# A change to a kernel

A Trainium2 kernel in raw Bass. Each change is traced through the code before it is run; then its result is given, and at the end why.

## The inputs

From the reference program:

~~~python
kernel_name = 'mk_recurrent_d1_jaxref_r4_1a93d0'
~~~

The reference program's inputs, by name, type and shape:

~~~text
L0_attn_x: float32 [8, 1024, 256]
L0_attn_w_down_q: float32 [128, 256]
L0_attn_w_down_kv: float32 [128, 256]
L0_attn_w_up_q: float32 [1024, 128]
L0_attn_w_up_k: float32 [1024, 128]
L0_attn_w_up_v: float32 [1024, 128]
L0_attn_w_out: float32 [256, 1024]
L0_attn_ln_scale: float32 [256]
L0_attn_ln_bias: float32 [256]
L0_ffn_router_w: float32 [8, 256]
L0_ffn_w1: float32 [8, 256, 1024]
L0_ffn_w2: float32 [8, 1024, 256]
~~~

## The kernel

This version passes the check below. Parts that the changes do not touch are left out, as marked.

~~~python
from contextlib import ExitStack
import numpy as np
import concourse.bass as bass
from concourse import mybir
F32, F32R, I32 = mybir.dt.float32, mybir.dt.float32r, mybir.dt.int32
ALU, ACT, AX = mybir.AluOpType, mybir.ActivationFunctionType, mybir.AxisListType
P = 128
NBATCH, S, D = 8, 1024, 256
H, DH, DL = 16, 64, 128
NE, FF = 8, 1024
NTOK = NBATCH * S
NT = NTOK // P
TB = S // P
KD = D // P
HALF = 512
NH2 = S // HALF
HP = H // 2
NPAIR = NBATCH * HP
KT = S // P
# ... lines 20 to 28 stand in the diff
SCALE = 1.0 / 8.0
READY = 2
BEFORE_W10 = 7936
BEFORE_W11 = 25344
class At:
    def __init__(self, base, off):
        self.base, self.off, self.u = base, off, off % 2
    def n(self, k=1, add=0):
        return self.base * (2 * k) + (self.off * k + add)
    def same(self, k, add=0):
# ... lines 39 to 44 stand in the diff
def wait_apart(eng, sem, value, own):
    wait(eng, sem, value)
    eng.sem_inc(own, 1)
class Phase:
    def __init__(self, nc, ctx, tag):
        self.nc, self.ctx, self.tag = nc, ctx, tag
    def sb(self, name, shape, dt=F32):
        return self.ctx.enter_context(self.nc.sbuf_tensor(f"{self.tag}_{name}", shape, dt))
    def ps(self, name, shape):
        return self.ctx.enter_context(self.nc.psum_tensor(f"{self.tag}_{name}", shape, F32))
    def sem(self, name):
        return self.ctx.enter_context(self.nc.semaphore(f"{self.tag}_{name}"))
    def block(self):
        return self.ctx.enter_context(self.nc.Block())
def project_parts(nc, ctx, io, scr, keep):
    with ExitStack() as tiles:
        ph = Phase(nc, tiles, "pj")
        sb, ps, sem = ph.sb, ph.ps, Phase(nc, ctx, "pj").sem
# ... lines 63 to 73 left out
        hT = [sb(f"hT{k}", [P, KD, S], F32R) for k in range(2)]
# ... lines 75 to 102 left out
        s_x = [sem(f"x{u}") for u in range(2)]
# ... lines 104 to 110 left out
        s_hs, s_hv, s_hr, s_hx = (sem(n) for n in ("hs", "hv", "hr", "hx"))
        STEPS = 12
        halves = [slice(f * TB // 2, (f + 1) * TB // 2) for f in range(2)]
        last = At(0, NBATCH - 1)
# ... lines 115 to 118 left out
        PASSES = ((0, 0), (0, 1), (1, 0))
        def count(a, k, add=0):
# ... lines 121 to 223 left out
        def vector(e, fill_top):
# ... lines 225 to 283 left out
            def two_best(a):
                tiles, cols = bass.ds(a.n(TB), TB), bass.ds(a.n(TB * NE), TB * NE)
                done = [0]
                def then(ins):
                    done[0] += 1
                    ins.then_inc(s_top, 1)
                    e.wait_ge(s_top, a.n(STEPS, done[0]))
                def wide(x):
                    return x.unsqueeze(2).broadcast_to((P, TB, NE))
                row = keep["logits"][:, cols].rearrange("p (t e) -> p t e", e=NE)
# ... lines 294 to 308 left out
                then(e.tensor_tensor(out=early["both"][:, cols].rearrange("p (t e) -> p t e", e=NE), in0=chosen[0], in1=chosen[1], op=ALU.add))
# ... lines 310 to 418 left out
        def tensor(e):
# ... lines 420 to 442 left out
            def value(a, t):
# ... lines 444 to 446 left out
                for cs, ws in PASSES:
                    for n in range(NH2):
                        cols = slice(n * HALF, (n + 1) * HALF)
                        mm = e.matmul(out[:, cols], cpt[a.u][:, 1, cs, t * P:(t + 1) * P], wv[ws][:, cols], start=(cs + ws == 0), stop=(cs == 1))
                mm.then_inc(s_pa, 1)
            def down(a):
                e.wait_ge(s_hh, a.n(2, 2))
                e.wait_ge(s_wlow, 2)
                for j, item in ((1, CKV), (0, CQ)):
                    out = fill(a, item)
                    for hs, ws in PASSES:
                        if hs == 1:
                            e.wait_ge(s_hl, a.n(2, 2))
                        for k in range(KD):
                            for n in range(NH2):
                                cols = slice(n * HALF, (n + 1) * HALF)
# ... lines 463 to 491 left out
def route_parts(nc, ctx, keep, pj):
    with ExitStack() as tiles:
        ph = Phase(nc, tiles, "rt")
        sb, sem = ph.sb, Phase(nc, ctx, "rt").sem
        early = pj["early"]
        below = sb("below", [P, 5 * TB * D + KD * S + 3 * NT * NE])
        C = NT * NE
        grp, part, tri, ones, newe = (early[n] for n in ("grp", "part", "tri", "ones", "newe"))
        m = [early[f"m{k}"] for k in range(2)]
        def by_expert(x):
            return x.rearrange("p (t e) -> p t e", e=NE)
# ... lines 503 to 520 stand in the diff
            e.wait_ge(s_dif, 1)
            e.activation(p2[:, :], dif[:, :], ACT.Exp).then_inc(s_exp, 1)
        def tensor(e, pt, pp):
            pj["chosen"](e)
            pj["emptied"](e)
            for n in range(2):
                e.matmul(pt[:, sides[n]], ones[:, :], early["both"][:, sides[n]], start=True, stop=True).then_inc(s_mm, 1)
                yield
            for n in range(2):
                e.matmul(pp[:, sides[n]], tri[:, :], early["both"][:, sides[n]], start=True, stop=True).then_inc(s_mm, 1)
                yield
        def vector(e, pt, pp):
            done = [0]
            def then(ins):
                done[0] += 1
                ins.then_inc(s_v, 1)
                e.wait_ge(s_v, done[0])
# ... lines 538 to 545 left out
            def floor(dst, src, n):
                then(e.tensor_scalar(dst, src, 1.0 / n, -(n - 1) / (2.0 * n), ALU.mult, ALU.add))
                then(e.tensor_scalar(dst, dst, WHOLE, None, ALU.add))
            yield
            e.tensor_tensor(out=dif[:, :], in0=m[1][:, :], in1=m[0][:, :], op=ALU.subtract).then_inc(s_dif, 1)
            then(e.tensor_tensor(out=cum[:, :, :], in0=cum[:, :, :], in1=tot[:, :, :], op=ALU.subtract))
            yield
            e.wait_ge(s_mm, 4)
# ... lines 554 to 573 stand in the diff
            for k in range(2):
                e.tensor_reduce(out=rk[:, :, k], in_=ranks_of[k], axis=AX.X, op=ALU.add).then_inc(s_mul, 1)
            yield
            for k in range(2):
# ... lines 578 to 587 stand in the diff
            e.wait_ge(s_exp, 1)
            then(e.tensor_scalar(kept, rk, float(CAP), None, ALU.is_lt))
            then(e.tensor_scalar(den[:, :], p2[:, :], 1.0, None, ALU.add))
            then(e.reciprocal(keep["mix"][:, :, 0], den[:, :]))
            then(e.tensor_tensor(out=keep["mix"][:, :, 1], in0=p2[:, :], in1=keep["mix"][:, :, 0], op=ALU.mult))
            e.tensor_tensor(out=keep["mix"][:, :, 0:2], in0=keep["mix"][:, :, 0:2], in1=kept, op=ALU.mult)
        def counted(e):
# ... lines 595 to 605 stand in the diff
        sb, ps, sem = ph.sb, ph.ps, Phase(nc, ctx, "at").sem
        NG = 8
        UNITS = NH2 * KT
        NSLOT_Q = S // P
        QB = HALF // P
        rows = [slice(0, DH), slice(DH, P)]
        bank = [slice(n * HALF, (n + 1) * HALF) for n in range(NH2)]
        PASSES = ((0, 0), (0, 1), (1, 0))
# ... lines 614 to 635 left out
        ones, osb, den, denc, recc, rec, oT = (bridge[n] for n in ("ones", "osb", "den", "denc", "recc", "rec", "oT"))
# ... lines 637 to 652 left out
        s_lo, s_fold, s_step, s_far, s_x, s_y = (sem(n) for n in ("lo", "fold", "step", "far", "x", "y"))
        s_pos = [sem(f"pos{h}") for h in range(2)]
# ... lines 655 to 659 left out
        s_one = [sem(f"one{n}") for n in range(NH2)]
        s_kept = sem("kept")
        s_rec = [sem(f"rec{n}") for n in range(NH2)]
# ... lines 663 to 669 stand in the diff
        def rotated(e, j, x):
            if isinstance(j.n(), int) and j.n() == 0:
                e.wait_ge(s_prod[x], 3)
# ... lines 673 to 690 left out
        def first_loads(e):
            for x in (Q, K):
                e.dma_start(c[x][:, :, :].bitcast(F32), scr["c"][0, x, :, :, :]).then_inc(s_ld[x][0], 16)
# ... lines 694 to 703 left out
        def sync(e, pj_value, pj_compressed, ex_sync):
# ... lines 705 to 764 left out
            def body(i, prev, ahead):
                if ahead == 1:
                    e.wait_ge(s_scat, 32 * NPAIR)
                    ex_sync["slots"](e)
                one = i.next(1)
                older = prev and not (isinstance(i.n(), int) and i.n() < 2)
                if ahead >= 3:
                    load(i.next(3), Q)
                max_row(i, 5, 1)
                max_row(i, 6, 0)
                if older:
                    each(prev.next(-1), 0)
                max_row(i, 6, 1)
                max_row(i, 7, 0)
                max_row(i, 7, 1)
                if older:
                    each(prev.next(-1), 1)
                if ahead:
                    load_v(one)
                    max_row(one, 0, 0)
                    max_row(one, 0, 1)
                    max_row(one, 1, 0)
                if ahead >= 3:
                    load(i.next(3), K)
                if ahead:
                    max_row(one, 1, 1)
                    max_row(one, 2, 0)
                if prev:
                    spread(prev, (0, 1))
                if ahead:
                    max_row(one, 2, 1)
                    for k in (3, 4):
                        for h in range(2):
                            max_row(one, k, h)
                    max_row(one, 5, 0)
                if prev:
                    if older:
                        store(prev.next(-1))
                    gather(prev, (0, 1))
# ... lines 804 to 817 left out
        def gpsimd(e):
# ... lines 819 to 830 left out
            def place(i):
# ... lines 832 to 842 left out
            def body(i, prev, ahead):
                if prev:
                    add_sums(prev, 1)
                if ahead:
                    add_sent(i, 0)
                if ahead >= 2:
                    add_swapped(i.next(2), Q)
                if ahead:
                    add_sums(i, 0)
                if ahead >= 2:
                    add_swapped(i.next(2), K)
                if ahead:
                    add_sent(i, 1)
                n = i.n()
                if isinstance(n, int):
                    for d in {2: (-2, -1, 0), NPAIR - 5: (0, 1), NPAIR - 4: (1, 2, 3)}.get(n, ()):
                        place(i.next(d))
                else:
                    place(i)
            def prologue():
                for x in (Q, K):
                    e.wait_ge(s_ld[x][0], 32)
                    whole = w[x][0][:, :, :].bitcast(F32).rearrange("p l (m o) -> p l m o", o=2)
# ... lines 866 to 878 left out
        def vector(e, ex_vector):
# ... lines 880 to 980 left out
            def body(i, prev, ahead):
                one, two = i.next(1), i.next(2)
                older = prev and not (isinstance(i.n(), int) and i.n() < 2)
                more, most = ahead >= 1, ahead >= 2
                for g in range(NG):
                    if g < 3 or more:
                        maximum(*(slot_of(i, g - 1) if g else (i, 5)), 1, s_x)
                    if g == 0 and more:
                        fold(one)
                    if g == 0 and not prev:
                        next(choice)
                    if g == 1 and more:
                        key_steps(one)
                    if g == 3 and most:
                        turn_cos(two, Q)
                    if g == 5 and most:
                        turn_sin(two, K)
                    if g == 7 and more:
                        low(one, K)
                    early, late = additions(i, prev, g)
                    for added in early:
                        add_keys(*added)
                    if g < 2 or more:
                        maximum(*slot_of(i, g), 0, s_y)
                    for added in late:
                        add_keys(*added)
                    if not ahead and g in (3, 7):
                        add_kept(i, g // 4)
                    if g == 2 and more:
                        low(one, Q)
                    if g == 3 and most:
                        turn_sin(two, Q)
                    if g == 4 and older:
                        normalise(prev.next(-1), 0)
                    if g == 4 and most:
                        turn_cos(two, K)
                    if g == 7 and prev:
                        recip(prev)
                    if g == 7 and older:
# ... lines 1020 to 1026 stand in the diff
            def tail(i):
                for n, k in ((1, KT - 2), (1, KT - 1)):
                    add_keys(i, n, k)
                for n in range(NH2):
                    normalise(i.next(-1), n)
                recip(i, slice(0, 1))
            run(e, prologue, body, tail)
# ... lines 1034 to 1041 left out
        def scalar(e, pj_value, ex_scalar):
            def exps(i, u):
                k, n = u % KT, u // KT
                e.wait_ge(s_st, i.n(UNITS, u + 1))
                wait(e, s_pv, i.n(UNITS, u - KT + 1))
# ... lines 1047 to 1115 left out
            def body(i, prev, ahead):
                one, two, three = (i.next(d) for d in (1, 2, 3))
                more = ahead >= 1
                for g in range(NG):
                    if g == 1 and not prev:
# ... lines 1121 to 1128 stand in the diff
                        gain(*slot_of(i, g), 0, s_x)
                    if g == 1 and prev:
                        out_copy(prev, 1)
# ... lines 1132 to 1168 left out
        def tensor(e, pj_value, ex_tensor):
# ... lines 1170 to 1190 left out
            def project_row(j, x, n, k, h, dst):
                ws, cs = PASSES[k]
# ... lines 1193 to 1324 left out
            def body(i, prev, ahead):
# ... lines 1326 to 1404 left out
def expert_parts(nc, ctx, bridge, io, scr, keep, seam):
    with ExitStack() as tiles:
        ph = Phase(nc, tiles, "ex")
        sb, ps, sem = ph.sb, ph.ps, Phase(nc, ctx, "ex").sem
        HL, LAG = 2, 4
        NQ = NF // 2
        W = KD * FF
        PASSES = ((0, 0), (0, 1), (1, 0))
# ... lines 1413 to 1416 left out
        slots, rows, half, xg = (bridge[n] for n in ("slots", "rows", "half", "xg"))
        w1, w2, hT = [None, None], [None, None], [None, None]
        w1[0] = sb("w10", [P, HL, NF, KD, P], F32R)
        w2[0] = sb("w20", [P, HL, NF, D], F32R)
        out = [sb(f"out{q}", [P, GT, D]) for q in range(2)]
        xT = [sb(f"xT{q}", [P, HL, KD, GP], F32R) for q in range(2)]
        hs = sb("hs", [P, NF, GP])
        hT[0] = sb("hT0", [P, HL, NF, GP], F32R)
        w1[1] = sb("w11", [P, HL, NF, KD, P], F32R)
        w2[1] = sb("w21", [P, HL, NF, D], F32R)
        hT[1] = sb("hT1", [P, HL, NF, GP], F32R)
        phid = ps("h", [P, NQ, HALF])
        ptr = ps("tr", [P, KD, HALF])
        po = ps("o", [P, GT, HALF])
        s_w1, s_w2, s_x, s_os = ([sem(f"{n}{q}") for q in range(2)] for n in ("w1", "w2", "x", "os"))
        s_rows = sem("rows")
        s_slots, s_tr, s_xh, s_xT, s_h, s_silu, s_hT, s_o, s_oe = (sem(n) for n in ("slots", "tr", "xh", "xT", "h", "act", "hT", "o", "oe"))
# ... lines 1434 to 1437 left out
        def half2(tile, k):
            return tile[:, k * (NF * D // 2):(k + 1) * (NF * D // 2)]
        def w1_half(q, s, k):
            return half1(w1[q][:, s, :, :, :].rearrange("p f k m -> p (f k m)"), k)
        def w2_half(q, s, k):
            return half2(w2[q][:, s, :, :].rearrange("p f d -> p (f d)"), k)
        def groups(e, body, after=None):
            for g in range(3):
# ... lines 1446 to 1454 stand in the diff
        def load_slots(e):
            e.dma_start(slots[:, :], scr["table"].rearrange("(p n) o -> p (n o)", p=P)).then_inc(s_slots, 16)
        def sync(e):
            e.wait_ge(s_w2l, 2 * (GROUPS - 1))
            e.dma_start(wraw, io["woT"].rearrange("(r p) d -> p r d", p=P)).then_inc(s_wo, 16)
            for k in range(2, 4):
                e.dma_start(seam["raw1"][:, :, (k - 2) * 2 * P:(k - 1) * 2 * P],
                            scr["o"].rearrange("(b r) p s -> b p r s", r=HP)[0, :, :, k * 2 * P:(k + 1) * 2 * P]).then_inc(seam["o"][k], 16)
            e.wait_ge(s_w2l, 2 * GROUPS)
            for k in range(2):
                e.dma_start(stage[0][:, :].rearrange("p (r s) -> p r s", r=HP)[:, :, k * 2 * P:(k + 1) * 2 * P],
                            scr["o"].rearrange("(b r) p s -> b p r s", r=HP)[0, :, :, k * 2 * P:(k + 1) * 2 * P]).then_inc(seam["o"][k], 16)
# ... lines 1467 to 1473 left out
            for k in range(2):
                e.wait_ge(seam["ol"], 2 * k + 2)
                e.dma_start(stage[0][:, :].rearrange("p (r s) -> p r s", r=HP)[:, :, k * 2 * P:(k + 1) * 2 * P],
                            scr["o"].rearrange("(b r) p s -> b p r s", r=HP)[1, :, :, k * 2 * P:(k + 1) * 2 * P]).then_inc(seam["o"][k], 16)
            for k in range(2):
                e.wait_ge(seam["x"][k], 16)
# ... lines 1480 to 1492 stand in the diff
                if g >= LAG:
                    scatter(g - LAG)
                if g >= 2:
                    e.wait_ge(s_w1l, 2 * (g - 1))
                weights(g, io["w1"], raw1[q], s_w1[q])
                if g == 0:
# ... lines 1499 to 1514 stand in the diff
                e.tensor_tensor(out=w1_half(a.u, 1, k), in0=half1(raw1[a.u], k), in1=w1_half(a.u, 0, k).bitcast(F32), op=ALU.subtract).then_inc(s_w1l, 1)
            def low2(a, k):
                e.wait_ge(s_w2h, a.n(2, k + 1))
                e.tensor_tensor(out=w2_half(a.u, 1, k), in0=half2(raw2[a.u], k), in1=w2_half(a.u, 0, k).bitcast(F32), op=ALU.subtract).then_inc(s_w2l, 1)
# ... lines 1519 to 1527 stand in the diff
            first = At(0, 0)
            if g == 0:
                e.wait_ge(s_slots, 16)
                e.tensor_scalar(half[:, :], slots[:, :], float(2 * NTOK - 1), 0.5, ALU.min, ALU.mult).then_inc(s_rows, 1)
                e.wait_ge(s_rows, 1)
                e.tensor_scalar(half[:, :], half[:, :], -0.25, WHOLE, ALU.add, ALU.add).then_inc(s_rows, 1)
                e.wait_ge(s_rows, 2)
                e.tensor_scalar(rows[:, :], half[:, :], -WHOLE, None, ALU.add).then_inc(s_rows, 1)
# ... lines 1536 to 1543 left out
                low2(first, 1)
        def vector(e, after):
            low1, low2, turned = vector_steps(e)
# ... lines 1547 to 1557 stand in the diff
                    turned(one)
                low1(one, 0)
                for j in range(NQ):
                    hidden(a, j)
                if not first:
                    turned(one)
                low1(one, 1)
                if not first:
                    outputs(a.next(-1))
                low2(one, 0)
                low2(one, 1)
# ... lines 1569 to 1572 left out
            e.tensor_tensor(out=wo[1][:, :, :], in0=wraw, in1=wo[0][:, :, :].bitcast(F32), op=ALU.subtract).then_inc(s_wl, 1)
# ... lines 1574 to 1576 left out
            def low(q):
                src, hi, lo = first_piece(q)
                e.wait_ge(seam["oh"], q + 1)
                e.tensor_tensor(out=lo, in0=src, in1=hi.bitcast(F32), op=ALU.subtract).then_inc(seam["ol"], 1)
            for q in range(TB // 2):
# ... lines 1582 to 1588 stand in the diff
            for q in range(TB // 2, TB):
                low(q)
        def scalar_steps(e):
            def high1(a, k):
                if k == 0:
                    e.wait_ge(s_w1[a.u], a.same(16, 16))
                    wait(e, s_h, a.n(NQ, -NQ))
                e.activation(w1_half(a.u, 0, k), half1(raw1[a.u], k), ACT.Copy).then_inc(s_w1h, 1)
            def high2(a, k):
                if k == 0:
                    e.wait_ge(s_w2[a.u], a.same(16, 16))
                    wait(e, s_o, a.n(1, -1))
# ... lines 1601 to 1608 left out
        def scalar(e):
            high1, high2 = scalar_steps(e)
            def silu(a, j):
                fs = slice(2 * j, 2 * j + 2)
                e.wait_ge(s_h, a.n(NQ, j + 1))
# ... lines 1614 to 1621 stand in the diff
                for j in range(NQ):
                    silu(a, j)
                high1(one, 1)
                high2(one, 0)
                high2(one, 1)
            groups(e, body)
# ... lines 1628 to 1630 left out
            for j in range(NQ):
                silu(At(0, GROUPS - 1), j)
            e.wait_ge(s_h, NQ * (GROUPS - 1))
            for q in range(TB):
                if q == TB // 2:
                    e.wait_ge(s_o, GROUPS - 1)
                e.wait_ge(seam["o"][q // 2], 16)
# ... lines 1638 to 1646 stand in the diff
        def tensor(e, after, emptied):
            def hidden(a, after=None):
                q = a.u
                e.wait_ge(s_xT, a.n(1, 1))
                for j in range(NQ):
                    if j % 2 == 0:
                        e.wait_ge(s_w1l, a.n(2, j // 2 + 1))
                    wait(e, s_silu, a.n(2 * NQ, 2 * j + 2 - 2 * NQ))
# ... lines 1655 to 1661 stand in the diff
                        after()
# ... lines 1663 to 1669 stand in the diff
                        if c == 0 and f % (NF // 2) == 0:
                            e.wait_ge(s_w2l, a.n(2, f // (NF // 2) + 1))
                        for hh, ws in PASSES:
                            mm = e.matmul(po[:, c, 0:D], hT[q][:, hh, f, c * P:(c + 1) * P], w2[q][:, ws, f, :],
                                          start=(hh + ws + f == 0), stop=(hh == 1 and f == NF - 1))
# ... lines 1675 to 1677 left out
            def body(a):
                first = isinstance(a.base, int) and a.off == 0
                if first:
                    turn(e, a.next(1))
                hidden(a, after if first else None)
                if not first:
                    turn(e, a.next(1))
                if first:
                    emptied()
                else:
                    down(a.next(-1))
# ... lines 1689 to 1694 left out
            e.wait_ge(s_silu, 2 * NQ * GROUPS)
# ... lines 1696 to 1704 left out
                "slots": load_slots, "vector_early": vector_early, "scalar_early": scalar_early, "tensor_early": lambda e: turn(e, At(0, 0))}
def main_phase(nc, sems, io, scr, keep, below, seam, pj, rt):
    with ExitStack() as ctx:
        sb = Phase(nc, ctx, "mid").sb
        bridge = {
            "oT": [sb(f"oT{u}", [P, S]) for u in range(2)],
            "osb": [[sb(f"osb{n}{u}", [P, HALF]) for u in range(2)] for n in range(NH2)],
            "den": [sb(f"den{n}", [P, HALF]) for n in range(NH2)],
            "ones": sb("ones", [P, 32]),
            "denc": sb("denc", [P, 2, NH2, HALF // P]),
            "recc": sb("recc", [P, 2, NH2, HALF // P]),
            "rec": [sb(f"rec{n}", [P, HALF]) for n in range(NH2)],
            "slots": sb("slots", [P, NSLOT // P], I32),
# ... lines 1718 to 1724 stand in the diff
        blk = Phase(nc, ctx, "mid").block()
        @blk.sync
        def _(e):
            value, compressed = pj["sync"](e, at["first_loads"])
            at["sync"](e, value, compressed, {"slots": ex["slots"]})
            ex["sync"](e)
        @blk.gpsimd
        def _(e):
# ... lines 1733 to 1736 left out
        def _(e):
# ... lines 1738 to 1741 left out
        def _(e):
# ... lines 1743 to 1746 left out
        def _(e):
# ... lines 1748 to 1750 left out
def combine_phase(nc, io, scr, keep, seam):
    with ExitStack() as ctx:
        ph = Phase(nc, ctx, "cb")
        sb, sem = ph.sb, ph.sem
        CT = TB // 2
        LEAD = TB - 2
        PASSES = ((0, 0), (0, 1), (1, 0))
# ... lines 1758 to 1766 left out
        sb("fit", [P, BEFORE_W10 - HP * CT * P - TB * D - (NX + 2) * D - 8 * TB])
        sb("w10_space", [P, HP, CT * P])
        eo = [sb(f"eo{u}", [P, TB, 2, D]) for u in range(2)]
# ... lines 1770 to 1774 left out
        s_oh, s_ol = (sem(n) for n in ("oh", "ol"))
        s_pj, s_att, s_mix, s_silu, s_mul, s_res, s_xn, s_g2 = (sem(n) for n in ("pj", "att", "mix", "silu", "mul", "res", "xn", "g2"))
# ... lines 1777 to 1782 left out
        def piece(q):
            k, pairs, cols = q // CT, slice(q % 2 * (HP // 2), (q % 2 + 1) * (HP // 2)), slice(q % CT // 2 * 2 * P, (q % CT // 2 + 1) * 2 * P)
# ... lines 1785 to 1791 left out
        def _(e):
            half = [slice(k * CT, (k + 1) * CT) for k in range(2)]
            def load_o(a, k):
                cols = slice(k * 2 * P, (k + 1) * 2 * P)
# ... lines 1796 to 1828 left out
                            scr["eo"].rearrange("(b t p k) d -> b p t (k d)", t=TB, p=P, k=2)[0, :, tiles, :]).then_inc(landed, 16)
# ... lines 1830 to 1847 left out
        def _(e):
# ... lines 1849 to 1904 left out
        def _(e):
            def high(a, q):
# ... lines 1907 to 1909 left out
                src, hi, _ = piece(q)
# ... lines 1911 to 1937 left out
        def _(e):
            def tile(a, t, first):
                w, cols = t // CT, slice(t % CT * P, (t % CT + 1) * P)
# ... lines 1941 to 1957 left out
def build(nc, io):
    with ExitStack() as ctx:
        def scratch(name, shape, dt=F32):
            return nc.dram_tensor(f"scr_{name}", shape, dt, kind="Internal").ap()
        scr = {
# ... lines 1963 to 1971 left out
        def sb(name, shape, dt=F32):
            return ctx.enter_context(nc.sbuf_tensor(f"keep_{name}", shape, dt))
        keep = {
# ... lines 1975 to 1979 left out
            "widx": sb("widx", [P, GROUPS], I32),
            "apart": ctx.enter_context(nc.semaphore("keep_apart")),
# ... lines 1982 to 1984 left out
        rt = route_parts(nc, sems, keep, pj)
        with ExitStack() as front:
            def asb(name, shape, dt=F32):
                return front.enter_context(nc.sbuf_tensor(f"at_{name}", shape, dt))
# ... lines 1989 to 1995 left out
        with ExitStack() as late:
            seam = {
                "stage": [late.enter_context(nc.sbuf_tensor(f"seam_stage{q}", [P, KD * FF + NF * D], F32)) for q in range(2)],
                "wo": [late.enter_context(nc.sbuf_tensor(f"seam_wo{w}", [P, HP, D], F32R)) for w in range(2)],
                "o": [late.enter_context(nc.semaphore(f"seam_o{k}")) for k in range(4)],
                "x": [late.enter_context(nc.semaphore(f"seam_x{k}")) for k in range(2)],
                "oh": late.enter_context(nc.semaphore("seam_oh")),
                "ol": late.enter_context(nc.semaphore("seam_ol")),
            }
            with ExitStack() as tiles:
                def over(name, dt=F32R):
                    return tiles.enter_context(nc.sbuf_tensor(f"seam_{name}", [P, HP, TB // 2 * P], dt))
                seam["raw1"] = over("raw1", F32)
                tiles.enter_context(nc.sbuf_tensor("seam_fit0", [P, BEFORE_W10 - HP * TB // 2 * P], F32))
                first_weights = over("oT11")
                tiles.enter_context(nc.sbuf_tensor("seam_fit1", [P, BEFORE_W11 - BEFORE_W10 - HP * TB // 2 * P], F32))
                seam["pj"] = [tiles.enter_context(nc.psum_tensor(f"seam_pj{t}", [P, HALF], F32)) for t in range(TB)]
                seam["oT"] = [[over("oT00"), over("oT01")], [over("oT10"), first_weights]]
            main_phase(nc, sems, io, scr, keep, below, seam, pj, rt)
            combine_phase(nc, io, scr, keep, seam)
def shape_constants():
# ... lines 2017 to 2021 left out
    signed = sin.T[dim // 2] * np.where(dim % 2 == 0, -1.0, 1.0).astype(np.float32)[:, None]
    e = np.tile(np.arange(NE, dtype=np.float32), TB)
    return {
        "cos": np.ascontiguousarray(cos.T[dim // 2]),
        "sin": np.ascontiguousarray(signed),
        "sin_other": np.ascontiguousarray(signed[np.arange(P) ^ 1]),
# ... lines 2028 to 2034 stand in the diff
    }
def kernel(**inputs):
    import concourse.bacc as bacc
    from concourse.bass_utils import run_bass_kernel_spmd
    a = {k: np.asarray(v) for k, v in inputs.items()}
# ... lines 2040 to 2062 left out
~~~

## The check

Each version is built for the chip and then run in the instruction-level simulator with its race detector on. The run must end, and the outputs must be finite and agree with the reference within bounds. A version can fail by a data race, a semaphore race, a deadlock, NaN or inf, wrong values, a read of memory that it has not written, or a refusal by the build. The simulator fills memory that was never written with NaN and refuses most reads of bytes that still belong to an earlier tile.

## Change 1, to the kernel above

~~~diff
--- before.py
+++ after.py
@@ -20,9 +20,13 @@
 CAP = int(1.25 * NTOK * 2 / NE) + 1
 GT = 2
 GP = GT * P
-GROUPS = (NTOK * 2 + NE * (GP - 1)) // GP
+HALVES = NE - 1
+TILES = NTOK * 2 // P + HALVES
+FULL = (TILES - HALVES) // GT
+GROUPS = FULL + HALVES
+SINGLE = GROUPS - 2 * HALVES
 NF = FF // P
-NSLOT = GROUPS * GP
+NSLOT = TILES * P
 EPS = 1e-5
 FAR = float(1 << 20)
 WHOLE = float(3 << 22)
@@ -39,6 +43,22 @@
         return self.base * k + ((self.off // 2) * k + add)
     def next(self, d):
         return At(self.base, self.off + d)
+def is_single(g):
+    return g >= SINGLE and (g - SINGLE) % 2 == 0
+def tiles_of(g):
+    return 1 if is_single(g) else GT
+def group_column(g):
+    behind = sum(is_single(x) for x in range(g))
+    return FULL + behind if is_single(g) else g - behind
+def tile_column(g):
+    n = group_column(g)
+    return GT * n if n < FULL else GT * FULL + n - FULL
+def width(a):
+    return tiles_of(a.n()) if isinstance(a.n(), int) else GT
+def moved(a):
+    if isinstance(a.n(), int):
+        return 16 * sum(tiles_of(g) for g in range(a.u, a.n(), 2))
+    return a.same(16 * GT)
 def wait(eng, sem, value):
     if not (isinstance(value, int) and value <= 0):
         eng.wait_ge(sem, value)
@@ -503,18 +523,19 @@
         rank = by_expert(sb("rank", [P, C])[:, :])
         oh = [by_expert(early[f"oh{k}"][:, :]) for k in range(2)]
         tot, cum = sb("tot", [P, NE, NT]), sb("cum", [P, NE, NT])
-        sb("half_space", [P, C])
-        first_rows = by_expert(sb("first_rows", [P, C])[:, :])
-        sb("den_space", [P, C])
-        second_rows = by_expert(sb("second_rows", [P, C])[:, :])
+        sb("osb_space", [P, 2 * C])
+        moves = by_expert(sb("moves", [P, C])[:, :])
+        place = by_expert(sb("place", [P, C])[:, :])
         ranks_of = [by_expert(early["both"][:, :]), rank]
-        rows_of = [first_rows, second_rows]
-        sb("ones_space", [P, 32])
-        past, who = sb("past", [P, GROUPS, NE - 1]), sb("who", [P, GROUPS])
-        counts, need, end, base = (sb(n, [P, NE]) for n in ("counts", "need", "end", "base"))
-        sb("rec_space", [P, HALF])
-        dif, p2, den = (sb(n, [P, NT]) for n in ("dif", "p2", "den"))
+        sb("den_end", [P, 64])
+        past, who, dif = sb("past", [P, GROUPS, NE - 1]), sb("who", [P, GROUPS]), sb("dif", [P, NT])
+        odd_past, odd_who, beyond = sb("odd_past", [P, HALVES, NE - 1]), sb("odd_who", [P, HALVES]), sb("beyond", [P, HALVES])
+        sb("rec_end", [P, 312])
+        counts, units, whole, end, base, odd, odd_end, odd_base, shift = (sb(n, [P, NE]) for n in ("counts", "units", "whole", "end", "base", "odd", "odd_end", "odd_base", "shift"))
+        first_odd = sb("first_odd", [P, 1])
+        p2, den = (sb(n, [P, NT]) for n in ("p2", "den"))
         rk, pos, over, kept, row, blk_of = (sb(n, [P, NT, 2])[:, :, :] for n in ("rk", "pos", "over", "kept", "row", "blk_of"))
+        rows_of = [by_expert(sb("first_rows", [P, C])[:, :]), place]
         s_v, s_mm, s_dif, s_exp, s_mul, s_done = (sem(n) for n in ("v", "mm", "dif", "exp", "mul", "done"))
         sides = [slice(n * C // 2, (n + 1) * C // 2) for n in range(2)]
         def scalar(e):
@@ -554,20 +575,46 @@
             then(e.tensor_tensor(out=rank, in0=by_expert(pp), in1=cum[:, :, :].rearrange("p e t -> p t e"), op=ALU.add))
             e.sem_inc(s_done, 1)
             yield
-            then(e.tensor_scalar(need[:, :], counts[:, :], float(CAP), float(GP - 1), ALU.min, ALU.add))
-            floor(need[:, :], need[:, :], GP)
-            then(e.tensor_scalar(need[:, :], need[:, :], -WHOLE, float(GP), ALU.add, ALU.mult))
-            then(e.tensor_tensor_scan(end[:, :], ones[:, 0:NE], need[:, :], 0.0, ALU.mult, ALU.add))
-            then(e.tensor_tensor(out=base[:, :], in0=end[:, :], in1=need[:, :], op=ALU.subtract))
-            base3 = base[:, :].unsqueeze(1).broadcast_to((P, NT, NE))
-            for k in range(2):
-                yield
-                e.tensor_tensor(out=rows_of[k], in0=oh[k], in1=base3, op=ALU.mult).then_inc(s_mul, 1)
-                e.tensor_tensor(out=ranks_of[k], in0=oh[k], in1=rank, op=ALU.mult).then_inc(s_mul, 1)
+            then(e.tensor_scalar(units[:, :], counts[:, :], float(CAP), float(P - 1), ALU.min, ALU.add))
+            floor(units[:, :], units[:, :], P)
+            then(e.tensor_scalar(units[:, :], units[:, :], -WHOLE, None, ALU.add))
+            floor(whole[:, :], units[:, :], GT)
+            then(e.tensor_scalar(whole[:, :], whole[:, :], -WHOLE, float(GP), ALU.add, ALU.mult))
+            then(e.tensor_tensor_scan(end[:, :], ones[:, 0:NE], whole[:, :], 0.0, ALU.mult, ALU.add))
+            then(e.tensor_tensor(out=base[:, :], in0=end[:, :], in1=whole[:, :], op=ALU.subtract))
+            yield
+            then(e.scalar_tensor_tensor(out=odd[:, :], in0=units[:, :], scalar=float(P), in1=whole[:, :], op0=ALU.mult, op1=ALU.subtract))
+            then(e.tensor_tensor_scan(odd_end[:, :], ones[:, 0:NE], odd[:, :], 0.0, ALU.mult, ALU.add))
+            then(e.tensor_scalar(first_odd[:, :], end[:, NE - 1:NE], float(FULL * GP), None, ALU.max))
+            then(e.tensor_scalar(odd_end[:, :], odd_end[:, :], first_odd[:, 0:1], None, ALU.add))
+            then(e.tensor_tensor(out=odd_base[:, :], in0=odd_end[:, :], in1=odd[:, :], op=ALU.subtract))
+            then(e.tensor_scalar(shift[:, :], odd_base[:, :], float(NSLOT), float(-(HALVES + GT) * P), ALU.is_ge, ALU.mult))
+            then(e.tensor_tensor(out=shift[:, :], in0=shift[:, :], in1=odd_base[:, :], op=ALU.add))
+            then(e.tensor_tensor(out=shift[:, :], in0=shift[:, :], in1=end[:, :], op=ALU.subtract))
+            def by_token(x):
+                return x[:, :].unsqueeze(1).broadcast_to((P, NT, NE))
+            yield
+            then(e.tensor_tensor(out=moves, in0=rank, in1=by_token(whole), op=ALU.is_ge))
+            then(e.tensor_tensor(out=moves, in0=moves, in1=by_token(shift), op=ALU.mult))
+            yield
+            then(e.tensor_tensor(out=place, in0=rank, in1=by_token(base), op=ALU.add))
+            then(e.tensor_tensor(out=place, in0=place, in1=moves, op=ALU.add))
+            e.sem_inc(s_done, 1)
             yield
             then(e.tensor_tensor(out=past[:, :, :], in0=grp[:, :].unsqueeze(2).broadcast_to((P, GROUPS, NE - 1)),
                                  in1=end[:, 0:NE - 1].unsqueeze(1).broadcast_to((P, GROUPS, NE - 1)), op=ALU.is_ge))
             then(e.tensor_reduce(out=who[:, :], in_=past[:, :, :], axis=AX.X, op=ALU.add))
+            for k in range(2):
+                yield
+                e.tensor_tensor(out=rows_of[k], in0=oh[k], in1=place, op=ALU.mult).then_inc(s_mul, 1)
+                e.tensor_tensor(out=ranks_of[k], in0=oh[k], in1=rank, op=ALU.mult).then_inc(s_mul, 1)
+            yield
+            then(e.tensor_tensor(out=odd_past[:, :, :], in0=grp[:, FULL:].unsqueeze(2).broadcast_to((P, HALVES, NE - 1)),
+                                 in1=odd_end[:, 0:NE - 1].unsqueeze(1).broadcast_to((P, HALVES, NE - 1)), op=ALU.is_ge))
+            then(e.tensor_reduce(out=odd_who[:, :], in_=odd_past[:, :, :], axis=AX.X, op=ALU.add))
+            then(e.tensor_scalar(beyond[:, :], grp[:, FULL:], end[:, NE - 1:NE], float(1 - NE), ALU.is_ge, ALU.mult))
+            then(e.tensor_tensor(out=odd_who[:, :], in0=odd_who[:, :], in1=beyond[:, :], op=ALU.add))
+            then(e.tensor_tensor(out=who[:, FULL:], in0=who[:, FULL:], in1=odd_who[:, :], op=ALU.add))
             e.tensor_scalar(keep["widx"][:, :], who[:, :], float(P), part[:, 0:1], ALU.mult, ALU.add).then_inc(s_done, 1)
             yield
             e.wait_ge(s_mul, 4)
@@ -578,10 +625,9 @@
                 e.tensor_reduce(out=pos[:, :, k], in_=rows_of[k], axis=AX.X, op=ALU.add).then_inc(s_mul, 1)
             yield
             e.wait_ge(s_mul, 8)
-            then(e.tensor_tensor(out=row, in0=rk, in1=pos, op=ALU.add))
-            floor(blk_of, row, P)
+            floor(blk_of, pos, P)
             then(e.tensor_scalar(blk_of, blk_of, -WHOLE, float(1 - NSLOT), ALU.add, ALU.mult))
-            then(e.scalar_tensor_tensor(out=row, in0=row, scalar=float(NSLOT // P), in1=blk_of, op0=ALU.mult, op1=ALU.add))
+            then(e.scalar_tensor_tensor(out=row, in0=pos, scalar=float(NSLOT // P), in1=blk_of, op0=ALU.mult, op1=ALU.add))
             then(e.tensor_scalar(over, rk, float(CAP), FAR, ALU.is_ge, ALU.mult))
             e.tensor_tensor(out=keep["fill"][:, :, :], in0=row, in1=over, op=ALU.add).then_inc(s_done, 1)
             yield
@@ -595,11 +641,11 @@
             e.wait_ge(s_v, 1)
         def ranked(e):
             e.wait_ge(s_done, 1)
-        def reduced(e):
-            e.wait_ge(s_mul, 8)
+        def placed(e):
+            e.wait_ge(s_done, 2)
         def done(e):
-            e.wait_ge(s_done, 3)
-        return {"vector": vector, "scalar": scalar, "tensor": tensor, "counted": counted, "ranked": ranked, "reduced": reduced, "done": done}
+            e.wait_ge(s_done, 4)
+        return {"vector": vector, "scalar": scalar, "tensor": tensor, "counted": counted, "ranked": ranked, "placed": placed, "done": done}
 def attend_parts(nc, ctx, below, bridge, io, scr, keep, pj, rt):
     with ExitStack() as tiles:
         ph = Phase(nc, tiles, "at")
@@ -663,7 +709,7 @@
         s_store = [sem(f"store{u}") for u in range(2)]
         s_idx, s_scat, s_made, s_blanked = (sem(n) for n in ("idx", "scat", "made", "blanked"))
         Q, K = 0, 1
-        ROUTED = ((0, 0), (0, 2), (0, 6), (0, 7), (1, 1), (1, 2), (1, 6), (2, 2), (2, 6))
+        ROUTED = {(0, 0): 1, (0, 2): 1, (0, 5): 1, (0, 6): 1, (0, 7): 1, (1, 2): 1, (1, 6): 2, (1, 7): 1, (2, 2): 1, (2, 6): 2, (2, 7): 1}
         route_at = [st[0][:, 0, :], pv[0][:, :]]
         def projected(j, x, n):
             return j.n(4, 2 * x + n + 1)
@@ -1020,7 +1066,7 @@
                         normalise(prev.next(-1), 1)
                     if not ahead:
                         ex_vector["early"](e, g)
-                    if isinstance(i.n(), int) and (i.n(), g) in ROUTED:
+                    for _ in range(ROUTED.get((i.n(), g), 0) if isinstance(i.n(), int) else 0):
                         next(choice, None)
                     if not prev and g == 7:
                         e.memset(ones[:, :], 1.0)
@@ -1121,8 +1167,8 @@
                         rt["scalar"](e)
                     if g == 5 and not prev:
                         rt["ranked"](e)
-                    if g == 1 and isinstance(i.n(), int) and i.n() == 2:
-                        rt["reduced"](e)
+                    if g == 4 and isinstance(i.n(), int) and i.n() == 1:
+                        rt["placed"](e)
                     if g == 5:
                         out_copy(i, 0)
                     if g < 2 or more:
@@ -1446,9 +1492,11 @@
                 body(At(0, g))
                 if after:
                     after(g)
-            with e.Fori(1, (GROUPS - 1) // 2 - 1) as it:
+            with e.Fori(1, (SINGLE - 1) // 2) as it:
                 for off in (1, 2):
                     body(At(it, off))
+            for g in range(SINGLE, GROUPS - 2):
+                body(At(0, g))
         def first_piece(q):
             k, pairs, cols = q // (TB // 2), slice(q % 2 * (HP // 2), (q % 2 + 1) * (HP // 2)), slice(q % (TB // 2) // 2 * 2 * P, (q % (TB // 2) // 2 + 1) * 2 * P)
             return [tile[:, pairs, cols] for tile in ((stage[0][:, :].rearrange("p (r s) -> p r s", r=HP), seam["raw1"])[k], *seam["oT"][k])]
@@ -1480,13 +1528,13 @@
         def gpsimd(e):
             def weights(g, rows, raw, landed):
                 e.indirect_dma_start(out=raw, out_offset=None, in_=rows,
-                                     in_offset=bass.IndirectOffsetOnAxis(ap=keep["widx"][:, g:g + 1], axis=0)).then_inc(landed, 16)
+                                     in_offset=bass.IndirectOffsetOnAxis(ap=keep["widx"][:, group_column(g):group_column(g) + 1], axis=0)).then_inc(landed, 16)
             def scatter(g):
                 e.wait_ge(s_oe, g + 1)
-                for c in range(GT):
+                for c in range(tiles_of(g)):
                     if g == GROUPS - 1 and c:
                         e.wait_ge(s_oe, GROUPS + 1)
-                    e.indirect_dma_start(out=scr["eo"], out_offset=bass.IndirectOffsetOnAxis(ap=slots[:, g * GT + c:g * GT + c + 1], axis=0),
+                    e.indirect_dma_start(out=scr["eo"], out_offset=bass.IndirectOffsetOnAxis(ap=slots[:, tile_column(g) + c:tile_column(g) + c + 1], axis=0),
                                          in_=out[g % 2][:, c, :], in_offset=None, bounds_check=2 * NTOK - 1, oob_is_err=False).then_inc(s_os[g % 2], 16)
             for g in range(GROUPS):
                 q = g % 2
@@ -1499,16 +1547,16 @@
                     e.wait_ge(s_rows, 3)
                 if g >= 2:
                     e.wait_ge(s_tr, g - 1)
-                for c in range(GT):
+                for c in range(tiles_of(g)):
                     e.indirect_dma_start(out=xg[q][:, c, :], out_offset=None, in_=scr["xn"].rearrange("b s d -> (b s) d"),
-                                         in_offset=bass.IndirectOffsetOnAxis(ap=rows[:, g * GT + c:g * GT + c + 1], axis=0)).then_inc(s_x[q], 16)
+                                         in_offset=bass.IndirectOffsetOnAxis(ap=rows[:, tile_column(g) + c:tile_column(g) + c + 1], axis=0)).then_inc(s_x[q], 16)
                 if g >= 2:
                     e.wait_ge(s_w2l, 2 * (g - 1))
                 weights(g, io["w2"], raw2[q], s_w2[q])
             for g in range(GROUPS - LAG, GROUPS):
                 scatter(g)
             for q in range(2):
-                e.wait_ge(s_os[q], 16 * GT * ((GROUPS - q + 1) // 2))
+                e.wait_ge(s_os[q], moved(At(0, GROUPS + (GROUPS - q) % 2)))
         def vector_steps(e):
             def low1(a, k):
                 e.wait_ge(s_w1h, a.n(2, k + 1))
@@ -1519,9 +1567,10 @@
             def turned(a):
                 e.wait_ge(s_tr, a.n(1, 1))
                 wait(e, s_h, a.n(NQ, -NQ))
-                e.tensor_copy(xT[a.u][:, 0, :, :], ptr[:, :, 0:GP]).then_inc(s_xh, 1)
+                cols = slice(0, width(a) * P)
+                e.tensor_copy(xT[a.u][:, 0, :, cols], ptr[:, :, cols]).then_inc(s_xh, 1)
                 e.wait_ge(s_xh, a.n(1, 1))
-                e.tensor_tensor(out=xT[a.u][:, 1, :, :], in0=ptr[:, :, 0:GP], in1=xT[a.u][:, 0, :, :].bitcast(F32), op=ALU.subtract).then_inc(s_xT, 1)
+                e.tensor_tensor(out=xT[a.u][:, 1, :, cols], in0=ptr[:, :, cols], in1=xT[a.u][:, 0, :, cols].bitcast(F32), op=ALU.subtract).then_inc(s_xT, 1)
             return low1, low2, turned
         def vector_early(e, g):
             low1, low2, turned = vector_steps(e)
@@ -1547,11 +1596,12 @@
             def hidden(a, j):
                 fs = slice(2 * j, 2 * j + 2)
                 e.wait_ge(s_silu, a.n(2 * NQ, 2 * j + 2))
-                e.tensor_tensor(out=hT[a.u][:, 1, fs, :], in0=hs[:, fs, :], in1=hT[a.u][:, 0, fs, :].bitcast(F32), op=ALU.subtract).then_inc(s_hT, 1)
+                cols = slice(0, width(a) * P)
+                e.tensor_tensor(out=hT[a.u][:, 1, fs, cols], in0=hs[:, fs, cols], in1=hT[a.u][:, 0, fs, cols].bitcast(F32), op=ALU.subtract).then_inc(s_hT, 1)
             def outputs(a):
-                wait(e, s_os[a.u], a.same(16 * GT))
+                wait(e, s_os[a.u], moved(a))
                 e.wait_ge(s_o, a.n(1, 1))
-                e.tensor_copy(out[a.u][:, :, :], po[:, :, 0:D]).then_inc(s_oe, 1)
+                e.tensor_copy(out[a.u][:, 0:width(a), :], po[:, 0:width(a), 0:D]).then_inc(s_oe, 1)
             def body(a, first=False):
                 one = a.next(1)
                 if first:
@@ -1582,7 +1632,7 @@
                 low(q)
                 if q == 2:
                     e.wait_ge(s_o, GROUPS)
-                    wait(e, s_os[last.u], last.same(16 * GT))
+                    wait(e, s_os[last.u], moved(last))
                     e.tensor_copy(out[last.u][:, 0, :], po[:, 0, 0:D]).then_inc(s_oe, 1)
             e.wait_ge(s_o, GROUPS + 1)
             e.tensor_copy(out[last.u][:, 1, :], po[:, 1, 0:D]).then_inc(s_oe, 1)
@@ -1614,8 +1664,10 @@
                 wait(e, s_hT, a.n(NQ, j + 1 - NQ))
                 if j == 0:
                     wait(e, s_o, a.n(1, -1))
-                e.activation(hT[a.u][:, 0, fs, :].rearrange("p f s -> p (f s)"), phid[:, j, :], ACT.Silu).then_inc(s_silu, 1)
-                e.activation(hs[:, fs, :].rearrange("p f s -> p (f s)"), phid[:, j, :], ACT.Silu).then_inc(s_silu, 1)
+                cols = slice(0, width(a) * P)
+                both = phid[:, j, :].rearrange("p (f s) -> p f s", f=2)[:, :, cols]
+                e.activation(hT[a.u][:, 0, fs, cols], both, ACT.Silu).then_inc(s_silu, 1)
+                e.activation(hs[:, fs, cols], both, ACT.Silu).then_inc(s_silu, 1)
             def body(a):
                 one = a.next(1)
                 high1(one, 0)
@@ -1638,9 +1690,9 @@
                 src, hi, lo = first_piece(q)
                 e.activation(hi, src, ACT.Copy).then_inc(seam["oh"], 1)
         def turn(e, a):
-            e.wait_ge(s_x[a.u], a.same(16 * GT, 16 * GT))
+            e.wait_ge(s_x[a.u], moved(a.next(2)))
             wait(e, s_xT, a.n())
-            for c in range(GT):
+            for c in range(width(a)):
                 for k in range(KD):
                     mm = e.transpose(ptr[:, k, c * P:(c + 1) * P], xg[a.u][:, c, k * P:(k + 1) * P], keep["ident"][:, :])
             mm.then_inc(s_tr, 1)
@@ -1655,7 +1707,7 @@
                     for f in (2 * j, 2 * j + 1):
                         for ws, xs in PASSES:
                             for k in range(KD):
-                                mm = e.matmul(phid[:, j, f % 2 * GP:(f % 2 + 1) * GP], w1[q][:, ws, f, k, :], xT[q][:, xs, k, :],
+                                mm = e.matmul(phid[:, j, f % 2 * GP:f % 2 * GP + width(a) * P], w1[q][:, ws, f, k, :], xT[q][:, xs, k, 0:width(a) * P],
                                               start=(ws + xs + k == 0), stop=(ws == 1 and k == KD - 1))
                     mm.then_inc(s_h, 1)
                     if j == 0 and after:
@@ -1663,7 +1715,7 @@
             def down(a, halves=False):
                 q = a.u
                 wait(e, s_oe, a.n())
-                for c in range(GT):
+                for c in range(width(a)):
                     for f in range(NF):
                         if c == 0 and f % 2 == 0:
                             e.wait_ge(s_hT, a.n(NQ, f // 2 + 1))
@@ -1718,7 +1770,7 @@
             "rows": sb("rows", [P, NSLOT // P], I32),
             "half": sb("half", [P, NSLOT // P]),
             "xg": [sb(f"xg{q}", [P, GT, D]) for q in range(2)],
-            "fit": sb("fit", [P, 270]),
+            "fit": sb("fit", [P, 296]),
         }
         at = attend_parts(nc, sems, below, bridge, io, scr, keep, pj, rt)
         ex = expert_parts(nc, sems, bridge, io, scr, keep, seam)
@@ -2028,7 +2080,7 @@
         "ident": np.eye(P, dtype=np.float32),
         "tri": np.triu(np.ones((P, P), np.float32), 1),
         "rev": np.broadcast_to(NE - e, (P, TB * NE)).copy(),
-        "grp": np.broadcast_to(np.arange(GROUPS, dtype=np.float32) * GP, (P, GROUPS)).copy(),
+        "grp": np.broadcast_to(np.concatenate([np.arange(FULL) * GP, FULL * GP + np.arange(HALVES) * P]).astype(np.float32), (P, GROUPS)).copy(),
         "part": np.arange(P, dtype=np.float32)[:, None],
         "newe": np.broadcast_to((np.arange(NT * NE) % NT != 0).astype(np.float32), (P, NT * NE)).copy(),
         "tok": ((np.arange(NT)[None, :, None] * P + np.arange(P)[:, None, None]) * 2 + np.arange(2)).astype(np.int32),
~~~

### Trace

1. Hunks in order.
 - Constants: HALVES=7, TILES=128+7=135, FULL=64, GROUPS=71 (unchanged), SINGLE=71-14=57, NSLOT=17280, so `NSLOT // P`=135 (was 142).
 - New helpers: `is_single`, `tiles_of`, `group_column`, `tile_column`, `width`, `moved`.
 - `route_parts` tiles are relaid with new `moves`, `place`, `odd_*`; `first_rows` is moved.
 - The vector generator gains segments, and `s_done` goes from 3 to 4.
 - `reduced` is replaced by `placed`; ROUTED becomes counts; the scalar guard moves from item 2 g 1 to item 1 g 4.
 - `groups` splits its loop at SINGLE.
 - gpsimd gathers and scatters, `turned`, `hidden`, `outputs`, `silu`, `turn` and `down` take widths. `s_x` and `s_os` values come from `moved`.
 - `fit` goes from 270 to 296, and `grp` is rebuilt.

2. Group maps. Singles are 57, 59, ..., 69, seven in all and all odd; 57+7=64 groups are doubles. `group_column(57)`=64, `group_column(58)`=57 and `group_column(70)`=63. `tile_column(57)`=128 and `tile_column(70)`=126. Each of the 135 columns is used once. Group 70 is a double, which fits the split of the last output.

3. Does the placement always fit? Units total at most 135. With eight odd experts the total is even, at most 134, so there are at most 63 pairs. The eighth odd then starts at 16384+7*128=17280=NSLOT and is moved by -9*128 to tile 126, the first tile of pair 63. `who` there is 7, which is that expert. With 67 pairs and one odd, `first_odd`=end=17152, tile 134. For columns at or past the end, `beyond` cancels the 7 and leaves `odd_who`. The arithmetic is right.

4. Space. With the tensors rounded to 32 bytes, the old bridge is 6208+3*144+1024+272=7936 floats, and the new one is 6208+3*136+1024+296=7936. Both equal BEFORE_W10, so the overlay that depends on that number is kept.

5. New vector operands. `first_odd[:, 0:1]` and `end[:, NE - 1:NE]` are [P, 1] fp32 pointer scalars, which the Trainium skill allows on the Vector engine, beside an fp32 immediate. `rows_of[1]` is `place` itself: k=0 reads it, then k=1 overwrites it in place, as `ranks_of[1]` does with `rank`. All of these operands are in SBUF.

6. `s_done` rises 1 (rank), 2 (place), 3 (widx), 4 (fill), all from vector in program order. `placed` waits for 2 and `done` for 4. The counts agree.

7. Is the new home of `place` free? It appears to lie over `den`, and it stays live until the `pos` reduction, which is late in item 2 by the ROUTED counts. The old `reduced` guard is gone. The lines that write `den` and `rec` are left out, so this stays open as a possible race and carries no verdict.

8. `groups`: `range(3)` gives 0, 1, 2. The old `Fori(1, 34)` ran `it` 1..33 and reached group 68. The new `Fori(1, (SINGLE - 1) // 2)` is `Fori(1, 28)`, so `it` is 1..27 and the groups are 3..56. `range(SINGLE, GROUPS - 2)` then gives 57..68. Coverage is the same as before.

9. Does any symbolic body touch a single group? The tensor `body` also runs `turn(e, a.next(1))`, one group ahead. On the last trip `it`=27, off=2, `a` is 27*2+2=56, and `a.next(1)` is At(it, 3), group 57, the first single. Its `n()` is a register expression there, so `isinstance(a.n(), int)` is false; `width` gives GT=2 and `moved` takes `return a.same(16 * GT)`.

10. The value waited for: `e.wait_ge(s_x[a.u], moved(a.next(2)))` is At(27, 5).same(32) = 27*32 + 2*32 = 928, on `s_x[1]`. The first loop trip checks the formula: `it`=1, off=2 turns group 5 with 1*32+64=96, and groups 1, 3 and 5 give 3*32=96. A middle trip, `it`=10, turns group 23: 320+64=384, and the twelve odd groups 1..23 give 384.

11. What arrives at the last trip: the odd groups 1..55 are 28 groups of 32, or 896. Group 57 is issued by gpsimd with an integer g, so `for c in range(tiles_of(g))` runs once and adds 16. `s_x[1]` stands at 912, short of 928.

12. Can a later gather fill the gap? The next increment on `s_x[1]` is from group 59. In that iteration gpsimd first meets `if g >= 2: e.wait_ge(s_tr, g - 1)`, which is 58. `s_tr` rises once per `turn`; groups 0..56 make 57, and the 58th is the turn of group 57, the very one that waits. Group 58's gather raises `s_x[0]` only. So tensor waits for 928, gpsimd waits for `s_tr`=58, and neither moves.

13. Could another increment reach `s_x[1]`? In the printed expert code only the `xg` gathers increment it, each by 16. The counter also has its own name in the "ex" phase, apart from the attention phase's `s_x`. The gap is real and does not depend on timing.

14. The same look-ahead hits `turned(one)` in vector, which would copy both tiles for group 57 on that trip. That is secondary, because `s_tr` never reaches 58. `silu`, `hidden` and `outputs` act on `a` or earlier, so inside the loop they meet only doubles and are right.

15. The tail waits: `moved(At(0, GROUPS + (GROUPS - q) % 2))` gives At(0, 72) for q=0, which sums the even groups 0..70 as 36*32=1152. For q=1 it gives At(0, 71), the odd groups 1..69, or 28*32+7*16=1008. Both are right but are never reached.

16. Weighing: the unresolved `den` overlay is only possible and rests on unseen lines. The symbolic turn of group 57 stalls on every schedule, with 912 against 928 and the only remaining source blocked behind it. The forecast is a hang in the expert phase at the last trip of the loop.

Verdict before the run: it deadlocks (chance of passing: 5 in 100).

### Result

The version deadlocked.

~~~text
DeadlockException: Deadlock detected!
simulate(): machine quiescent with 7 timeline(s) still parked — deadlock:
  Core 0: DVE waits for PE, PE waits for PL, PL waits for DVE.
  The program has branches, so an instruction said to be still to come may never run.
  Core 0: DVE is stuck at I-5415 (RegisterAlu, just before kernel.py:1571): ex_tr (Sem220) is 57 and must be >= 58. PE I-11919 (Matmult, kernel.py:1697) adds 1 on each pass of its loop, and PE is stuck in that loop at I-12059; 14 more instructions would add to it.
  Core 0: PE is stuck at I-12059 (EventSemaphore, just before kernel.py:1697): ex_x1 (Sem215) is 912 and must be >= 928. PL I-3140 (DMACopy, kernel.py:1551) would add 16, but comes 7 instructions after I-3128, where PL is stuck; 5 more instructions would add to it.
  Core 0: PL is stuck at I-3128 (RegisterMove, just before kernel.py:1537): ex_oe (Sem227) is 55 and must be >= 56. DVE I-5386 (TensorCopy, kernel.py:1604) adds 1 on each pass of its loop, and DVE is stuck in that loop at I-5415; 17 more instructions would add to it.
  Core 0: SP is stuck at I-1291 (DMACopy, kernel.py:1507): ex_w2l (Sem231) is 114 and must be >= 140. DVE I-5388 (TensorTensor, kernel.py:1566) adds 1 on each pass of its loop, and DVE is stuck in that loop at I-5415; 29 more instructions would add to it.
  Core 0: ACT is stuck at I-7691 (Activation, kernel.py:1651): ex_o (Sem226) is 55 and must be >= 56. PE I-11988 (Matmult, kernel.py:1725) adds 1 on each pass of its loop, and PE is stuck in that loop at I-12059; 17 more instructions would add to it.
~~~

## Trying a fix

Steps 9 to 12 found it: PE waits for `ex_x1` 928 at 912, DVE for `ex_tr` 58 at 57. The last loop trip looks ahead to group 57 symbolically. Groups 55 and 56 must be unrolled, which gives `turn` and `turned` (step 14) an integer group alike.

~~~diff
--- before.py
+++ after.py
@@ -1493,8 +1493,8 @@
                 if after:
                     after(g)
-            with e.Fori(1, (SINGLE - 1) // 2) as it:
+            with e.Fori(1, (SINGLE - 1) // 2 - 1) as it:
                 for off in (1, 2):
                     body(At(it, off))
-            for g in range(SINGLE, GROUPS - 2):
+            for g in range(SINGLE - 2, GROUPS - 2):
                 body(At(0, g))
         def first_piece(q):
~~~

The loop now covers groups 3 to 54 and looks no further than group 55, a double. The unrolled part covers 55 to 68. Its turn of group 57 waits for 28*32+16=912, the value already reached, and copies one tile. Parities and the other counts stay as they were. The remaining risk is a second fault in the single groups or the final two, partly in left-out lines, or in the routing values, which only a finished run compares. Chance of passing: 88 in 100.

The patched version passed the check.

The pass confirms that the unrolled groups 55 and 56 clear the deadlock and that the single groups after them give right values; the patched version was not run on a chip. It cures the fault and adds no wait. All that it gives up is one loop trip, now two unrolled bodies, and the narrow groups stay. The cause leans on step 12, but Pool's first wait there is `e.wait_ge(s_oe, g + 1)`, not the one on `s_tr`.

## Why change 1 failed

The count that `turn` waits for must cover the gathers on that semaphore up to the group that is turned, and must not exceed what can still arrive while `turn` waits. For a register index `moved` counts every group as a double, so at group 57 it asks for 16 more than can arrive. Before the change each group brought `16 * GT`, so a symbolic look-ahead was always exact. The rule comes from the code. A chip would park too (not run): the Trainium skill, in "Debugging Trainium Hangs", lists unsatisfiable semaphore waits as a cause.

The trace in hindsight. The forecast was right. Steps 9 to 11 decided it.

Step 12 is false in "gpsimd first meets `if g >= 2: e.wait_ge(s_tr, g - 1)`" and "gpsimd waits for `s_tr`=58". Iteration 59 starts with `scatter(g - LAG)`, group 55, whose wait on `s_oe` is where Pool is parked. The increment it lacks is vector's `outputs(a.next(-1))`, which comes after `turned(one)`, and DVE is what waits there for `s_tr`. The `s_tr` wait would also block Pool, so the circle stands.

Step 7 rested on left-out lines. The patched version keeps that layout and the check found no race in it. Step 14's double copy of group 57 in `turned(one)` goes with the same repair, since 57 is then an integer.

To carry over. When some groups of a loop shrink and a helper picks counts by whether the index is a Python int, check the farthest look-ahead (`a.next(1)`) of the last symbolic trip, not only the group that the trip itself handles.
